# A change to a kernel

A Trainium2 kernel in raw Bass. Each change is traced through the code before it is run; then its result is given, and at the end why.

## The inputs

From the reference program:

~~~python
kernel_name = 'mk_flamingo_gated_d4_seqx_r8_8ae23c'
~~~

The reference program's inputs, by name, type and shape:

~~~text
x: float32 [128, 64, 128]
ctx_1024: float32 [128, 64, 128]
mask_BxS_ik0: int32 [128, 64]
mask_Bx1xSxS2_ik1: int32 [128, 1, 64, 64]
mask_BxS2_ik1: int32 [128, 64]
g_xattn: float32 [4]
g_ffn: float32 [4]
L0_xattn_igate_w: float32 [8, 384]
L0_xattn_igate_b: float32 [8]
L0_xattn_fgate_w: float32 [8, 384]
L0_xattn_fgate_b: float32 [8]
L0_xattn_norm_w: float32 [128]
L0_ffn_w1_w: float32 [512, 128]
L0_ffn_w1_s: float32 [512]
L0_ffn_w2_w: float32 [512, 128]
L0_ffn_w2_s: float32 [512]
L0_ffn_h1_w: float32 [512, 512]
L0_ffn_h1_s: float32 [512]
L0_ffn_h2_w: float32 [512, 512]
L0_ffn_h2_s: float32 [512]
L0_ffn_w3_w: float32 [128, 512]
L0_ffn_w3_s: float32 [128]
L1_xattn_wq: float32 [128, 128]
L1_xattn_bq: float32 [128]
L1_xattn_wk: float32 [128, 128]
L1_xattn_bk: float32 [128]
L1_xattn_wv: float32 [128, 128]
L1_xattn_bv: float32 [128]
L1_xattn_wo: float32 [128, 128]
L1_xattn_bo: float32 [128]
L1_ffn_w_gate: float32 [384, 128]
L1_ffn_w_up: float32 [384, 128]
L1_ffn_w_down: float32 [128, 384]
L2_xattn_W_out: float32 [128, 128]
L2_xattn_b_out: float32 [128]
L2_ffn_Wg: float32 [8, 128, 128]
L2_ffn_Wu: float32 [8, 128, 128]
L2_ffn_Wd: float32 [8, 128, 128]
L2_ffn_Wr: float32 [128, 8]
L2_ffn_temperature: float32 [1]
L3_xattn_Wq_w: float32 [128, 128]
L3_xattn_Wq_b: float32 [128]
L3_xattn_Wk_w: float32 [128, 128]
L3_xattn_Wk_b: float32 [128]
L3_ffn_wqkv: float32 [2, 128, 1536]
L3_ffn_q_scale: float32 [2, 64]
L3_ffn_k_scale: float32 [2, 64]
L3_ffn_wo: float32 [2, 512, 128]
L3_ffn_ln_g: float32 [2, 128]
L3_ffn_ln_b: float32 [2, 128]
L3_ffn_w1: float32 [2, 128, 682]
L3_ffn_b1: float32 [2, 682]
L3_ffn_w2: float32 [2, 341, 128]
L3_ffn_b2: float32 [2, 128]
~~~

## The kernel

This version passes the check below. Parts that the changes do not touch are left out, as marked.

~~~python
from contextlib import ExitStack
import numpy as np
import concourse.bass as bass
from concourse import mybir
F32 = mybir.dt.float32
BF16 = mybir.dt.bfloat16
I32 = mybir.dt.int32
I16 = mybir.dt.int16
ALU = mybir.AluOpType
ACT = mybir.ActivationFunctionType
AX = mybir.AxisListType.X
P = 128
S = 64
NB = 128
NT = NB * S // P
PAIRS = NT // 2
CH = 512
# ... lines 18 to 22 left out
def past(n):
    return n + 1
class Stage:
# ... lines 26 to 34 left out
    def sb(self, name, shape, dt=F32):
        return self.stack.enter_context(self.nc.sbuf_tensor(f"{self.name}_{name}", list(shape), dt))
    def two(self, name, shape, dt=F32):
        return [self.sb(f"{name}{j}", shape, dt) for j in range(2)]
    def sem(self, name):
        self.sems.append(self.nc.alloc_semaphore(f"{self.name}_{name}"))
        return self.sems[-1]
    def counter(self, name, start=1):
        sem = self.sem(name)
# ... lines 44 to 47 left out
def at(it, j, lag, work, pairs=PAIRS):
    pair, j = it + (j + lag) // 2, (j + lag) % 2
    if not isinstance(pair, int) or 0 <= pair < pairs:
        work(pair, j)
def steps(eng, step, pairs=PAIRS):
    for it in (-1, 0):
# ... lines 54 to 58 left out
    for it in (pairs - 1, pairs):
# ... lines 60 to 119 left out
def normed(dve, m, dst, t, src=None):
    src = m.X if src is None else src
    return dve.tensor_scalar(dst, src[:, t, :], m.mean[:, bass.ds(t, 1)], m.rstd[:, bass.ds(t, 1)],
                             ALU.subtract, ALU.mult)
def per_head(ap, h, w):
    return ap.rearrange("p (h w) -> p h w", h=h, w=w)
def spread_heads(ap, w):
    return ap[:, :, None].broadcast_to([ap.shape[0], ap.shape[1], w])
def repeat_heads(ap, h):
    return ap[:, None, :].broadcast_to([ap.shape[0], h, ap.shape[1]])
def gated_memory(nc, m, d):
    H, W = 8, 16
    KW = H * S
    with Stage(nc, "gates") as st:
        wq, wk, wv = st.sb("wq", [P, 2 * H]), st.sb("wk", [P, 2 * H]), st.sb("wv", [P, 2 * H])
# ... lines 135 to 222 left out
    with Stage(nc, "memory") as st:
        xn, qT, ctxT = st.two("xn", [P, P]), st.two("qT", [P, P]), st.two("ctxT", [P, P])
# ... lines 225 to 227 left out
        vd = st.two("vd", [P, 2, H // 2, 2, W + 1])
        dmat, cT = st.two("dmat", [P, H, S]), st.two("cT", [P, H // 2, P])
        top, low, den = st.two("top", [P, H]), st.two("low", [P, H]), st.two("den", [P, H])
# ... lines 231 to 235 left out
        ones_set = st.sem("ones_set")
# ... lines 237 to 279 left out
                    dve.tensor_reduce(top[j][:], z, AX, ALU.max).then_inc(e["max_done"][j], 1)
# ... lines 281 to 414 left out
                    dve.tensor_tensor(xs, xs, out[j][:], ALU.add).then_inc(n["added"][j], 1)
# ... lines 416 to 453 left out
        last = normed(dve, m, dst[:, t], first + t)
    return last
def feature_major(nc, m, name, dst, router=None, prefetch=()):
# ... lines 457 to 528 left out
        last = dve.bn_stats(m.S6[:, first + k, :], m.X[:, first + k, :])
    return last
def l0_ffn(nc, m, d, own):
    F = 4
    xnT = own.enter_context(nc.sbuf_tensor("l0f_xnT", [P, NT, P], F32))
# ... lines 534 to 541 left out
    with Stage(nc, "l0f") as st:
# ... lines 543 to 546 left out
        down, scaled_y, added = st.sem2("down"), st.sem2("scaled_y"), st.sem2("added")
# ... lines 548 to 610 left out
def l2_ffn(nc, m, d, own):
    E = 8
    LOWER, UPPER, CENTER = 0.5 - float(np.log(4.0 / 3.0)), 0.5, 1.0 / float(np.e)
    xnT = own.enter_context(nc.sbuf_tensor("l2f_xnT", [P, NT, P], F32))
# ... lines 615 to 684 left out
    with Stage(nc, "l2f") as st:
        gate, hid = st.two("gate", [P, 2, CH]), st.two("hid", [P, 2, CH])
        up, silued, hidden, down = (st.sem2(n) for n in ("up", "silued", "hidden", "down"))
        added = [st.counter(f"added{j}", TPC + 1) for j in range(2)]
# ... lines 689 to 691 left out
        with nc.Block() as block:
# ... lines 693 to 704 left out
            def _(pe):
                def expand(it, e, j):
                    x = xnT[:, bass.ds(it * 8 + 4 * j, TPC), :]
                    pe.wait_ge(added[j], used(it * E + e - 1))
# ... lines 709 to 734 left out
            def _(dve):
# ... lines 736 to 739 left out
                def add(it, e, j):
                    dve.wait_ge(down[j], past(it * E + e + 1))
                    dve.wait_ge(added[j], used(it * E + e))
                    for t in range(TPC):
                        tile = it * 8 + 4 * j + t
                        dve.scalar_tensor_tensor(m.X[:, tile, :], bank(j, e, 0)[:, t * P:t * P + P],
                                                 mix[:, tile, e:e + 1], m.X[:, tile, :],
                                                 ALU.mult, ALU.add).then_inc(added[j], 1)
                def measure(it, j):
                    dve.wait_ge(added[j], used(it * E + E))
# ... lines 750 to 765 left out
def attention16(nc, m, d, name, projected, gate_at):
    H, W = 16, 8
    E = H // 2
    G = E // 2
    n_pair = 2 * (W + 1)
    with Stage(nc, name) as st:
        wo, bo = st.sb("wo", [P, P]), st.sb("bo", [1, P])
        loads = [(wo[:], d[f"{name}_wo"]), (bo[:], d[f"{name}_bo"])]
        if projected:
            wq, wk, wv = st.sb("wq", [P, P]), st.sb("wk", [P, P]), st.sb("wv", [P, P])
# ... lines 776 to 781 left out
            xnT, kT = st.two("xnT", [P, P]), st.two("kT", [P, P])
# ... lines 783 to 790 left out
        vd = st.two("vd", [P, 2, E, 2, W + 1])
        prob, pT = st.two("prob", [P, H, S]), st.two("pT", [P, 2 * G, P])
        top, inv = st.two("top", [P, H]), st.two("inv", [P, H])
        o, oT = st.two("o", [P, P]), st.two("oT", [P, P])
        loaded, masked, ones_set = st.sem("loaded"), st.sem("masked"), st.sem("ones_set")
# ... lines 796 to 801 left out
        A, G0, F = [x[:] for x in m.A], [x[:, 0:CH] for x in m.B], [x[:, CH:2 * CH] for x in m.B]
        k_in = kT if projected else ctxT
        n_masked = 5 if projected else 3
        with nc.Block() as block:
            @block.sync
            def _(sp):
                for tile, src in loads:
                    sp.dma_start(tile, src).then_inc(loaded, 16)
# ... lines 810 to 819 left out
            def _(pool):
                for j in range(2):
                    for b in range(2):
                        pool.tensor_copy(vd[j][:, b, :, :, W], repeat_heads(m.half[:], E)).then_inc(ones_set, 1)
                with pool.Fori(0, PAIRS) as it:
                    for j in range(2):
# ... lines 826 to 829 left out
                        pool.wait_ge(scored[j], past(it))
# ... lines 831 to 843 left out
            def _(dve):
# ... lines 845 to 847 left out
                def keep_v(it, j):
                    dve.wait_ge(q_set[j], past(it + 1))
                    dve.wait_ge(mixed[j], past(it))
                    v = F[j][:, 2 * P:4 * P].rearrange("p (b g u w) -> p b g u w", b=2, g=E, u=2)
                    b_v = bv[:].rearrange("p (g u w) -> p g u w", g=E, u=2)
                    for u in range(2):
                        r = slice(u * S, u * S + S)
                        last = dve.tensor_tensor(vd[j][r, :, :, u, 0:W], v[r, :, :, u],
                                                 b_v[r, None, :, u].broadcast_to([S, 2, E, W]), ALU.add)
                    last.then_inc(values[j], 1)
                def shift(it, j):
                    s = per_head(A[j], H, S)
                    dve.wait_ge(scored[j], past(it + 1))
                    dve.tensor_reduce(top[j][:], s, AX, ALU.max).then_inc(max_done[j], 1)
                    dve.wait_ge(max_done[j], past(it + 1))
# ... lines 863 to 865 left out
                def outputs(it, j):
                    out = G0[j][:, 0:H * (W + 1)].rearrange("p (h w) -> p h w", h=H)
                    dve.wait_ge(mixed[j], past(it + 1))
                    dve.reciprocal(inv[j][:], out[:, :, W]).then_inc(inverted[j], 1)
                    dve.wait_ge(inverted[j], past(it + 1))
# ... lines 871 to 873 left out
                def update(it, j):
                    t = it * 2 + j
                    dve.wait_ge(out_done[j], past(it + 1))
                    dve.scalar_tensor_tensor(m.X[:, t, :], G0[j][:, P:2 * P],
                                             m.tanh_g[:, gate_at:gate_at + 1], m.X[:, t, :],
                                             ALU.mult, ALU.add).then_inc(added[j], 1)
                    dve.wait_ge(added[j], past(it + 1))
                    dve.bn_stats(m.S6[:, t, :], m.X[:, t, :])
                for j in range(2):
                    if projected:
                        dve.memset(vd[j][:, :, :, :, 0:W], 0.0).then_inc(masked, 1)
# ... lines 885 to 892 left out
                dve.wait_ge(ones_set, 4)
# ... lines 894 to 902 left out
            def _(act):
# ... lines 904 to 908 left out
                def copy_x(it, j):
                    act.wait_ge(turned[j], past(it + 1))
                    if projected:
                        act.wait_ge(proj[j], past(it))
                        act.copy(xnT[j][:], F[j][:, 0:P]).then_inc(copied[j], 1)
                    else:
                        act.wait_ge(scored[j], past(it))
                        keep_q(j, lambda dst, src, u: act.copy(dst, src)).then_inc(q_set[j], 1)
                def set_k(it, j):
                    act.wait_ge(turned[j], past(it + 1))
                    act.wait_ge(spread[j], past(it))
                    act.activation(kT[j][:], F[j][:, P:2 * P], ACT.Identity, bias=bk[:]).then_inc(k_set[j], 1)
                def set_q(it, j):
                    act.wait_ge(proj[j], past(it + 1))
                    act.wait_ge(scored[j], past(it))
# ... lines 924 to 934 left out
                def copy_p(it, j):
                    act.wait_ge(p_turned[j], past(it + 1))
                    act.wait_ge(mixed[j], past(it))
                    act.copy(pT[j][:], A[j].rearrange("p (g q) -> p g q", g=2 * G)).then_inc(p_copied[j], 1)
                def copy_o(it, j):
                    act.wait_ge(o_turned[j], past(it + 1))
                    act.wait_ge(out_done[j], past(it))
                    act.copy(oT[j][:], G0[j][:, 0:P]).then_inc(o_copied[j], 1)
# ... lines 943 to 955 left out
            def _(pe):
                def turn_x(it, j):
# ... lines 958 to 968 left out
                    pe.transpose(F[j][:, 0:P], xn[j][:], m.ident[:]).then_inc(turned[j], 1)
# ... lines 970 to 973 left out
                def scores(it, j):
                    pe.wait_ge(p_copied[j], past(it))
# ... lines 976 to 984 left out
                    last.then_inc(scored[j], 1)
# ... lines 986 to 991 left out
                def mix(it, j):
                    pe.wait_ge(p_copied[j], past(it + 1))
                    pe.wait_ge(values[j], past(it + 1))
                    pe.wait_ge(added[j], past(it))
# ... lines 996 to 1004 left out
                def turn_o(it, j):
                    pe.wait_ge(o_done[j], past(it + 1))
                    pe.transpose(G0[j][:, 0:P], o[j][:], m.ident[:]).then_inc(o_turned[j], 1)
                def project_o(it, j):
                    pe.wait_ge(o_copied[j], past(it + 1))
# ... lines 1010 to 1014 left out
                pe.wait_ge(ones_set, 4)
# ... lines 1016 to 1029 left out
def l3_xattn(nc, m, d, own):
    with Stage(nc, "l3x") as st:
# ... lines 1032 to 1035 left out
        xn, xnT, qT, kT = (st.two(n, [P, P]) for n in ("xn", "xnT", "qT", "kT"))
# ... lines 1037 to 1039 left out
        prob, pT = st.two("prob", [P, P]), st.two("pT", [P, P])
        top, total, inv = (st.two(n, [P, 1]) for n in ("top", "total", "inv"))
        loaded, masked, zeroed = st.sem("loaded"), st.sem("masked"), st.sem("zeroed")
        arrived = st.counter("arrived")
        (ctx_in, normed_x, turned, copied, proj, q_set, scored, times, plus, max_done, exped,
         p_turned, p_copied, mixed, inverted, gated, added) = (
            st.sem2(n) for n in ("ctx_in", "normed_x", "turned", "copied", "proj", "q_set", "scored",
                                 "times", "plus", "max_done", "exped", "p_turned", "p_copied", "mixed",
                                 "inverted", "gated", "added"))
        with nc.Block() as block:
            @block.sync
            def _(sp):
                for tile, src in loads:
                    sp.dma_start(tile[:], d[src]).then_inc(loaded, 16)
                parts = 8
                tiles = NT // parts
                with sp.Fori(0, parts) as part:
# ... lines 1057 to 1062 left out
                    for j in range(2):
                        sp.sem_inc(ctx_in[j], tiles // 2)
            @block.vector
            def _(dve):
# ... lines 1067 to 1069 left out
                def weigh(it, j):
                    t = it * 2 + j
                    dve.wait_ge(scored[j], past(it + 1))
                    dve.wait_ge(exped[j], past(it))
                    dve.tensor_tensor(score[j][:], m.B[j][:, 0:S], factor[:, t, :], ALU.mult).then_inc(times[j], 1)
# ... lines 1075 to 1077 left out
                    dve.tensor_reduce(top[j][:], score[j][:], AX, ALU.max, negate=True).then_inc(max_done[j], 1)
                def invert(it, j):
                    dve.wait_ge(exped[j], past(it + 1))
                    dve.reciprocal(inv[j][:], total[j][:]).then_inc(inverted[j], 1)
                    dve.wait_ge(inverted[j], past(it + 1))
                    dve.tensor_scalar(inv[j][:], inv[j][:], m.tanh_g[:, 3:4], None, ALU.mult).then_inc(gated[j], 1)
                def update(it, j):
# ... lines 1085 to 1087 left out
                    dve.scalar_tensor_tensor(m.X[:, t, :], m.B[j][:, 2 * P:3 * P], inv[j][:], m.X[:, t, :],
                                             ALU.mult, ALU.add).then_inc(added[j], 1)
                def measure(it, j):
                    dve.wait_ge(added[j], past(it + 1))
                    dve.bn_stats(m.S6[:, it * 2 + j, :], m.X[:, it * 2 + j, :])
                for j in range(2):
                    dve.memset(prob[j][:], 0.0).then_inc(zeroed, 1)
# ... lines 1095 to 1106 left out
            def _(act):
                def copy_x(it, j):
                    act.wait_ge(turned[j], past(it + 1))
                    act.wait_ge(proj[j], past(it))
                    act.copy(xnT[j][:], m.A[j][:, 0:P]).then_inc(copied[j], 1)
                def set_qk(it, j):
                    act.wait_ge(proj[j], past(it + 1))
                    act.wait_ge(scored[j], past(it))
                    act.activation(kT[j][:], m.A[j][:, P:2 * P], ACT.Identity, bias=bk[:])
                    act.activation(qT[j][:], m.A[j][:, 2 * P:3 * P], ACT.Identity, bias=bq[:]).then_inc(q_set[j], 1)
                def exps(it, j):
                    act.wait_ge(max_done[j], past(it + 1))
                    act.wait_ge(inverted[j], past(it))
# ... lines 1120 to 1125 left out
                def copy_p(it, j):
                    act.wait_ge(p_turned[j], past(it + 1))
                    act.wait_ge(mixed[j], past(it))
                    act.copy(pT[j][:], m.B[j][:, CH:CH + P]).then_inc(p_copied[j], 1)
# ... lines 1130 to 1138 left out
            def _(pe):
                def turn_x(it, j):
                    pe.wait_ge(normed_x[j], past(it + 1))
                    pe.wait_ge(q_set[j], past(it))
                    pe.transpose(m.A[j][:, 0:P], xn[j][:], m.ident[:]).then_inc(turned[j], 1)
# ... lines 1144 to 1148 left out
                def scores(it, j):
                    pe.wait_ge(q_set[j], past(it + 1))
                    pe.wait_ge(added[j], past(it))
# ... lines 1152 to 1154 left out
                    last.then_inc(scored[j], 1)
                def turn_p(it, j):
                    pe.wait_ge(exped[j], past(it + 1))
                    pe.transpose(m.B[j][:, CH:CH + P], prob[j][:], m.ident[:]).then_inc(p_turned[j], 1)
                def mix(it, j):
                    pe.wait_ge(p_copied[j], past(it + 1))
# ... lines 1161 to 1171 left out
def quantizer(nc, m, name, maxima, scale, inverse):
    with Stage(nc, name) as st:
        own, all_ = st.sb("own", [P, 1]), st.sb("all", [P, 1])
        own_max, all_max, step = st.sem("own_max"), st.sem("all_max"), st.sem("step")
        with nc.Block() as block:
            @block.vector
            def _(dve):
                dve.tensor_reduce(own[:], maxima, AX, ALU.max).then_inc(own_max, 1)
# ... lines 1180 to 1187 left out
def l1_ffn(nc, m, d, own):
    F = 3
    BLOCK = 32
    NBL = 3 * F * P // BLOCK
# ... lines 1192 to 1201 left out
    with Stage(nc, "l1f_w") as st:
        w, q = st.sb("w", [P, 3 * F * P]), st.sb("q", [P, 3 * F * P])
        big, inv = st.sb("big", [P, NBL]), st.sb("inv", [P, NBL])
        loaded, step, turned, ready = st.sem("loaded"), st.sem("step"), st.sem("turned"), st.sem("ready")
        with nc.Block() as block:
# ... lines 1207 to 1210 left out
            def _(dve):
                blocks = lambda x: x[:].rearrange("p (n k) -> p n k", k=BLOCK)
# ... lines 1213 to 1226 left out
                dve.tensor_tensor(blocks(q), blocks(q), spread_heads(big[:], BLOCK), ALU.mult).then_inc(ready, 1)
# ... lines 1228 to 1237 left out
    with Stage(nc, "l1f_xmax") as st:
        ends = st.sb("ends", [P, 2, NT])
        found = st.sem("found")
        spread_mean = m.mean[:, None, :].broadcast_to([P, 2, NT])
        spread_rstd = m.rstd[:, None, :].broadcast_to([P, 2, NT])
        with nc.Block() as block:
            @block.vector
            def _(dve):
                dve.tensor_reduce(ends[:, 0], m.X[:], AX, ALU.max)
                dve.tensor_reduce(ends[:, 1], m.X[:], AX, ALU.min).then_inc(found, 1)
# ... lines 1248 to 1253 left out
    with Stage(nc, "l1f_x") as st:
# ... lines 1255 to 1258 left out
        with nc.Block() as block:
# ... lines 1260 to 1283 left out
            def _(act):
# ... lines 1285 to 1288 left out
                def copy_x(it, j):
                    act.wait_ge(turned[j], past(it + 1))
                    act.copy(xT[:, bass.ds(it * 8 + 4 * j, TPC), :], bank[j]).then_inc(copied[j], 1)
# ... lines 1292 to 1336 left out
    with Stage(nc, "l1f_ug") as st:
# ... lines 1338 to 1342 left out
        with nc.Block() as block:
# ... lines 1344 to 1370 left out
            def _(dve):
                def keep(c, o, rounded_in, src, dst, kept):
                    dve.wait_ge(rounded_in, done(c, o))
                    dve.tensor_scalar(tokens(dst, o, c), src[:, o], -ROUND, 32767.0, ALU.add, ALU.min).then_inc(kept, 1)
# ... lines 1375 to 1386 left out
                def find(c, o):
                    dve.wait_ge(times[o], past(c + 1))
                    dve.tensor_reduce(maxima[:, 0, bass.ds(c * F + o, 1)], h[:, o], AX, ALU.max,
# ... lines 1390 to 1408 left out
    def small(name, *ops):
        with Stage(nc, name) as st:
            step = st.sem("step")
            with nc.Block() as block:
                @block.vector
                def _(dve):
                    for n, op in enumerate(ops):
# ... lines 1416 to 1424 left out
    with Stage(nc, "l1f_h") as st:
        sig, h, hr, prod = (st.sb(n, [P, F, CH]) for n in ("sig", "h", "hr", "prod"))
# ... lines 1427 to 1429 left out
        with nc.Block() as block:
# ... lines 1431 to 1446 left out
            def _(dve):
# ... lines 1448 to 1466 left out
                def find(c, o):
                    dve.wait_ge(product, done(c, o))
                    dve.tensor_reduce(maxima[:, 0, bass.ds(c * F + o, 1)], prod[:, o], AX, ALU.max,
# ... lines 1470 to 1489 left out
    with Stage(nc, "l1f_down") as st:
        prod, oq = st.two("prod", [P, F, CH]), st.two("oq", [P, F, CH])
        multiplied, rounded, quantized, down, added = (
            st.sem2(n) for n in ("multiplied", "rounded", "quantized", "down", "added"))
        with nc.Block() as block:
            @block.vector
            def _(dve):
# ... lines 1497 to 1505 left out
                def update(it, j):
                    xs = m.X[:, bass.ds(it * 8 + 4 * j, TPC), :]
                    dve.wait_ge(down[j], past(it + 1))
                    dve.scalar_tensor_tensor(xs, banks[j][0].rearrange("p (t w) -> p t w", t=TPC), m.tanh_g[:, 5:6], xs,
                                             ALU.mult, ALU.add).then_inc(added[j], 1)
                    dve.wait_ge(added[j], past(it + 1))
# ... lines 1512 to 1530 left out
            def _(pe):
                def contract(it, j):
                    pe.wait_ge(quantized[j], past(it + 1))
                    pe.wait_ge(added[j], past(it))
# ... lines 1535 to 1537 left out
                                             wT[:, 2 * F + o], start=(o == 0), stop=(o == F - 1))
                    last.then_inc(down[j], 1)
                def step(it, j):
                    at(it, j, 0, contract, CHUNK_PAIRS)
                steps(pe, step, CHUNK_PAIRS)
HEADS3, W3 = 8, 64
INNER = HEADS3 * W3
HID3 = int(P * 4 * 2 / 3)
PARTS3 = [(n, min(P, HID3 - n)) for n in range(0, HID3, P)]
def local_attention(nc, m, d, y, layer):
    G = HEADS3 // 2
    with Stage(nc, f"la{layer}") as st:
        wq, wk, wv = (st.sb(n, [P, INNER]) for n in ("wq", "wk", "wv"))
        wo = st.sb("wo", [P, G, P])
        cos, sin = st.sb("cos", [P, 2, W3]), st.sb("sin", [P, 2, W3])
        by, by_swapped = st.sb("by", [P, 2, W3]), st.sb("by_swapped", [P, 2, W3])
        half_power = st.sb("half_power", [P, 2 * HEADS3])
# ... lines 1555 to 1589 stand in the diff
                for tile, src in loads:
                    sp.dma_start(tile[:], src).then_inc(loaded, 16)
            @block.scalar
            def _(act):
                def copy_y(it, j):
                    act.wait_ge(y_turned[j], past(it))
                    act.copy(ys[j][:], y[:, it * 2 + j, :]).then_inc(y_copied[j], 1)
# ... lines 1597 to 1606 stand in the diff
                    act.activation(sq[j][:, 0], F0[j], ACT.Square)
                    act.activation(sq[j][:, 1], F1[j], ACT.Square).then_inc(squared[j], 1)
# ... lines 1609 to 1633 stand in the diff
                    at(it, j, -1, copy_p)
                    at(it, j, 2, copy_h)
                    at(it, j, 0, exps)
                    at(it, j, 2, squares)
                    at(it, j, 1, values)
                    at(it, j, -1, copy_o)
                steps(act, step)
            @block.vector
            def _(dve):
                def lengths(it, j):
                    dve.wait_ge(squared[j], past(it + 1))
                    dve.wait_ge(rooted[j], past(it))
                    dve.tensor_reduce(length[j][:], sq[j][:].rearrange("p n (h w) -> p (n h) w", h=HEADS3), AX,
                                      ALU.add).then_inc(summed[j], 1)
                    dve.wait_ge(summed[j], past(it + 1))
                    dve.tensor_scalar(length[j][:], length[j][:], 1e-24, None, ALU.max).then_inc(floored[j], 1)
                def normalize(it, j):
                    dve.wait_ge(rooted[j], past(it + 1))
                    dve.wait_ge(qk_turned[j], past(it))
                    for n, src in enumerate((F0[j], F1[j])):
                        last = dve.tensor_tensor(per_head(qk[j][:, n], HEADS3, W3), per_head(src, HEADS3, W3),
                                                 spread_heads(rlen[j][:, n * HEADS3:(n + 1) * HEADS3], W3), ALU.mult)
                    last.then_inc(scaled[j], 1)
                def cosines(it, j):
                    dve.wait_ge(scaled[j], past(it + 1))
                    dve.wait_ge(rotated[j], past(it))
                    heads = lambda x: x.rearrange("p n (h w) -> p n h w", h=HEADS3)
# ... lines 1661 to 1705 stand in the diff
                    at(it, j, -1, outputs)
                    at(it, j, 2, lengths)
                    at(it, j, -2, add)
# ... lines 1709 to 1717 stand in the diff
                    for j in range(2):
                        pool.wait_ge(floored[j], past(it + 1))
                        pool.wait_ge(scaled[j], past(it))
                        pool.tensor_tensor(rlen[j][:], length[j][:], half_power[:], ALU.pow).then_inc(rooted[j], 1)
                        x = qk[j][:].rearrange("p n (h w) -> p n h w", h=HEADS3)
                        z = sq[j][:].rearrange("p n (h w) -> p n h w", h=HEADS3)
                        along = lambda w: sin[:, :, None, w].broadcast_to([P, 2, HEADS3, w.stop - w.start])
                        lo, hi = slice(0, W3 // 2), slice(W3 // 2, W3)
                        pool.wait_ge(scaled[j], past(it + 1))
                        pool.tensor_tensor(z[:, :, :, lo], x[:, :, :, hi], along(lo), ALU.mult)
                        pool.tensor_tensor(z[:, :, :, hi], x[:, :, :, lo], along(hi), ALU.mult).then_inc(sined[j], 1)
                        pool.wait_ge(sined[j], past(it + 1))
                        pool.wait_ge(cosed[j], past(it + 1))
                        pool.tensor_tensor(qk[j][:], turned[j][:], sq[j][:], ALU.add).then_inc(rotated[j], 1)
            @block.tensor
            def _(pe):
                def turn_y(it, j):
                    pe.wait_ge(y_copied[j], past(it + 1))
                    pe.wait_ge(q_copied[j], past(it))
                    pe.matmul(F0[j][0:S, 0:P], ys[j][:, 0:P // 2], m.ident[:], start=True, stop=True)
                    pe.matmul(F0[j][S:P, 0:P], ys[j][:, P // 2:P], m.shift[:], start=True, stop=True)\
# ... lines 1739 to 1753 stand in the diff
                    pe.wait_ge(v_kept[j], past(it + 1))
                    for n, dst in enumerate((F0[j], F1[j])):
                        for g in range(G):
# ... lines 1757 to 1789 stand in the diff
                    for g in range(G):
                        last = pe.transpose(G0[j][:, g * P:g * P + P], o[j][:, g * P:g * P + P], m.ident[:])
                    last.then_inc(o_turned[j], 1)
                def project(it, j):
                    pe.wait_ge(o_copied[j], past(it + 1))
                    for g in range(G):
# ... lines 1796 to 1802 stand in the diff
                    at(it, j, -2, project)
                    at(it, j, 2, turn_y)
                    at(it, j, 0, scores)
                    at(it, j, 2, make_qk)
                    at(it, j, -1, mix)
                    at(it, j, 1, make_v)
                    at(it, j, -1, turn_o)
                steps(pe, step)
def gated_gelu(nc, m, d, y, layer):
    with Stage(nc, f"gg{layer}") as st:
        F = len(PARTS3)
        w1, w2 = st.sb("w1", [P, 2 * HID3]), st.sb("w2", [P, F, P])
        b1, b2 = st.sb("b1", [P, 2, F]), st.sb("b2", [1, P])
        lg, lb = st.sb("lg", [P, 1]), st.sb("lb", [P, 1])
        loads = [(w1, "l3f_w1"), (w2, "l3f_w2"), (b1, "l3f_b1"), (b2, "l3f_b2"), (lg, "l3f_lg"), (lb, "l3f_lb")]
        half_power = st.sb("half_power", [P, TPC])
        h, hT = st.two("h", [P, TPC, P]), st.two("hT", [P, CH])
        stats = st.two("stats", [P, TPC, 6])
        mean, delta, var, rstd = (st.two(n, [P, TPC]) for n in ("mean", "delta", "var", "rstd"))
        gate, hid = st.two("gate", [P, F, CH]), st.two("hid", [P, F, CH])
        loaded, ready = st.sem("loaded"), st.sem("ready")
        (moved, h_set, stat, parts, terms, aggregated, rooted, normed_h, turned, copied, up, gelued, hidden, down, added) = (
            st.sem2(n) for n in ("moved", "h_set", "stat", "parts", "terms", "aggregated", "rooted", "normed_h", "turned",
                                 "copied", "up", "gelued", "hidden", "down", "added"))
        A0, A1 = [x[:, 0:CH] for x in m.A], [x[:, CH:2 * CH] for x in m.A]
        B0, B1 = [x[:, 0:CH] for x in m.B], [x[:, CH:2 * CH] for x in m.B]
        up_bank = lambda j, o: (A0, A1)[o % 2][j]
        gate_bank = lambda j, o: (B0, B1)[o % 2][j]
        with nc.Block() as block:
            @block.sync
            def _(sp):
                for tile, src in loads:
                    sp.dma_start(tile[:], d[src][layer]).then_inc(loaded, 16)
            @block.vector
            def _(dve):
# ... lines 1838 to 1874 left out
                def add(it, j):
                    dve.wait_ge(down[j], past(it + 1))
                    ty = y[:, bass.ds(it * 8 + 4 * j, TPC), :]
                    dve.tensor_tensor(ty, ty, A1[j].rearrange("p (t w) -> p t w", t=TPC), ALU.add)\
                       .then_inc(added[j], 1)
# ... lines 1880 to 1898 left out
            def _(act):
                def copy_h(it, j):
                    act.wait_ge(turned[j], past(it + 1))
                    act.wait_ge(hidden[j], past(it * F))
                    act.activation(hT[j][:], B0[j], ACT.Identity, scale=lg[:], bias=lb[:]).then_inc(copied[j], 1)
                def gelus(it, j):
                    for o, (_, k) in enumerate(PARTS3):
# ... lines 1906 to 1914 left out
            def _(pe):
# ... lines 1916 to 1919 left out
                def turn(it, j):
                    pe.wait_ge(normed_h[j], past(it + 1))
                    for t in range(TPC):
                        last = pe.transpose(B0[j][:, t * P:t * P + P], h[j][:, t], m.ident[:])
                    last.then_inc(turned[j], 1)
                def expand(it, j):
                    pe.wait_ge(copied[j], past(it + 1))
                    pe.wait_ge(added[j], past(it))
                    for o, (n, k) in enumerate(PARTS3):
                        if o >= 2:
                            pe.wait_ge(hidden[j], past(it * F + o - 1))
                        pe.matmul(up_bank(j, o)[0:k], w1[:, n:n + k], hT[j][:], start=True, stop=True)
                        pe.matmul(gate_bank(j, o)[0:k], w1[:, HID3 + n:HID3 + n + k], hT[j][:],
                                  start=True, stop=True).then_inc(up[j], 1)
                def contract(it, j):
                    pe.wait_ge(hidden[j], past(it * F + F))
                    for t in range(TPC):
                        dst = A1[j][:, t * P:t * P + P]
                        pe.matmul(dst, m.ones_row[:], b2[:], start=True, stop=False)
                        for o, (_, k) in enumerate(PARTS3):
                            last = pe.matmul(dst, hid[j][0:k, o, t * P:t * P + P], w2[0:k, o],
# ... lines 1941 to 1949 left out
def l3_ffn(nc, m, d, own):
# ... lines 1951 to 1961 left out
    with Stage(nc, "l3f_out") as st:
        with nc.Block() as block:
            @block.vector
            def _(dve):
                with dve.Fori(0, NCH) as it:
                    for xs, ys in ((m.X[:, bass.ds(it * TPC, TPC), :], y[:, bass.ds(it * TPC, TPC), :]),):
                        dve.scalar_tensor_tensor(xs, ys, m.tanh_g[:, 7:8], xs, ALU.mult, ALU.add)
class Memory:
    def __init__(self, nc, ctx):
        def sb(name, shape, dt=F32):
            return ctx.enter_context(nc.sbuf_tensor(name, list(shape), dt))
# ... lines 1973 to 1975 left out
        self.ident, self.ident_bf = sb("ident", [P, P]), sb("ident_bf", [P, P], BF16)
# ... lines 1977 to 1980 left out
        self.causal, self.causal_bf = sb("causal", [P, S]), sb("causal_bf", [P, S], BF16)
        self.half = sb("half", [P, 2])
# ... lines 1983 to 1986 left out
        self.A = [ctx.enter_context(nc.psum_tensor(f"A{j}", [P, 1024], F32)) for j in range(2)]
        self.B = [ctx.enter_context(nc.psum_tensor(f"B{j}", [P, 1024], F32)) for j in range(2)]
def store(nc, m, d):
    with Stage(nc, "store") as st:
        stored = st.sem("stored")
# ... lines 1992 to 2028 left out
def rotary_tables():
    f = np.float32
    half = np.arange(0, W3, 2, dtype=f)
# ... lines 2032 to 2039 left out
    both = lambda t: np.ascontiguousarray(np.tile(np.stack([t * scale, t / scale], axis=1), (2, 1, 1)).astype(f))
# ... lines 2041 to 2058 left out
def more_layout(d, v, rows, T):
# ... lines 2060 to 2078 left out
    keys = np.broadcast_to(v["mask_BxS2_ik1"].reshape(NT, 2, 1, S), (NT, 2, S, S))
# ... lines 2080 to 2116 left out
~~~

## The check

Each version is built for the chip and then run in the instruction-level simulator with its race detector on. The run must end, and the outputs must be finite and agree with the reference within bounds. A version can fail by a data race, a semaphore race, a deadlock, NaN or inf, wrong values, a read of memory that it has not written, or a refusal by the build. The simulator fills memory that was never written with NaN and refuses most reads of bytes that still belong to an earlier tile.

## Change 1, to the kernel above

~~~diff
--- before.py
+++ after.py
@@ -1555,35 +1555,32 @@
         loads = [(wq, d["l3f_wq"][layer]), (wk, d["l3f_wk"][layer]), (wv, d["l3f_wv"][layer]),
                  (wo, d["l3f_wo"][layer]), (cos, d["c_cos"]), (sin, d["c_sin"]), (by, d["l3f_scale"][layer]),
                  (by_swapped, d["l3f_scale_swapped"][layer])]
-        ys, hT, hT2 = st.two("ys", [P, P]), st.two("hT", [P, P]), st.two("hT2", [P, 2, 2, S])
+        ys, hT = st.two("ys", [P, P]), st.two("hT", [P, P])
         sq, qk, turned = (st.two(n, [P, 2, INNER]) for n in ("sq", "qk", "turned"))
         length, rlen = st.two("length", [P, 2 * HEADS3]), st.two("rlen", [P, 2 * HEADS3])
         qT = st.two("qT", [P, G, P])
-        kd = st.two("kd", [P, G, 2, 2, S])
-        vd = st.two("vd", [P, 2, G, 2, W3 + 1])
-        prob, pT = st.two("prob", [P, HEADS3, S]), st.two("pT", [P, G, P])
+        kT = st.two("kT", [P, G, P])
+        vd = st.two("vd", [P, 2, G, W3 + 1])
+        prob, pT = st.two("prob", [P, G, 2, S]), st.two("pT", [P, G, P])
         top, inv = st.two("top", [P, HEADS3]), st.two("inv", [P, HEADS3])
         o, oT = st.two("o", [P, INNER]), st.two("oT", [P, G, P])
         loaded, ready, ones_set = st.sem("loaded"), st.sem("ready"), st.sem("ones_set")
+        tiles_ready = st.sem("tiles_ready")
         (y_copied, y_turned, h_copied, qk_made, squared, summed, floored, rooted, scaled, v_made, v_kept,
-         cosed, sined, rotated, qk_turned, q_copied, k_kept_low, k_kept_high, scored, max_done,
+         cosed, sined, rotated, qk_turned, q_copied, k_copied, scored, max_done,
          shifted, exped, p_turned, p_copied, mixed, inverted, o_done, o_turned, o_copied, out_done, added) = (
             st.sem2(n) for n in ("y_copied", "y_turned", "h_copied", "qk_made", "squared", "summed", "floored",
                                  "rooted", "scaled", "v_made", "v_kept", "cosed", "sined",
-                                 "rotated", "qk_turned", "q_copied", "k_kept_low", "k_kept_high", "scored",
+                                 "rotated", "qk_turned", "q_copied", "k_copied", "scored",
                                  "max_done", "shifted", "exped", "p_turned", "p_copied", "mixed", "inverted",
                                  "o_done", "o_turned", "o_copied", "out_done", "added"))
         F0, F1 = [x[:, 0:CH] for x in m.A], [x[:, CH:2 * CH] for x in m.A]
         G0, G1 = [x[:, 0:CH] for x in m.B], [x[:, CH:2 * CH] for x in m.B]
         blocks = lambda x: x.rearrange("p (g q) -> p g q", g=G)
-        def keep_v(eng_copy, j, u):
-            r = slice(u * S, u * S + S)
-            for b, src in enumerate((F0[j], F1[j])):
-                last = eng_copy(vd[j][r, b, :, u, 0:W3], src.rearrange("p (g u w) -> p g u w", g=G, u=2)[r, :, u])
-            return last
-        def keep_k(eng_copy, j, u):
-            r = slice(u * S, u * S + S)
-            return eng_copy(kd[j][r, :, :, u], F1[j].rearrange("p (g b k) -> p g b k", g=G, b=2)[r])
+        both = [x[:].rearrange("p (u c) -> p u c", u=2) for x in m.B]
+        sim = [x[:, :, 0:G * S].rearrange("p u (g k) -> p u g k", g=G) for x in both]
+        half = [x[:, :, G * S:CH] for x in both]
+        out = [x[:, :, 0:G * (W3 + 1)].rearrange("p u (g w) -> p u g w", g=G) for x in both]
         with nc.Block() as block:
             @block.sync
             def _(sp):
@@ -1597,10 +1594,7 @@
                 def copy_h(it, j):
                     act.wait_ge(y_turned[j], past(it + 1))
                     act.wait_ge(v_made[j], past(it))
-                    act.copy(hT[j][:], F0[j][:, 0:P])
-                    for b in range(2):
-                        last = act.copy(hT2[j][:, b], repeat_heads(F0[j][:, b * S:b * S + S], 2))
-                    last.then_inc(h_copied[j], 1)
+                    act.copy(hT[j][:], F0[j][:, 0:P]).then_inc(h_copied[j], 1)
                 def squares(it, j):
                     act.wait_ge(qk_made[j], past(it + 1))
                     act.wait_ge(rotated[j], past(it))
@@ -1609,25 +1603,25 @@
                 def values(it, j):
                     act.wait_ge(v_made[j], past(it + 1))
                     act.wait_ge(mixed[j], past(it))
-                    keep_v(act.copy, j, 0)
-                    keep_v(act.copy, j, 1).then_inc(v_kept[j], 1)
+                    act.copy(vd[j][:, :, :, 0:W3], F0[j].rearrange("p (b g w) -> p b g w", b=2, g=G))\
+                       .then_inc(v_kept[j], 1)
                 def copy_qk(it, j):
                     act.wait_ge(qk_turned[j], past(it + 1))
                     act.wait_ge(scored[j], past(it))
                     act.copy(qT[j][:], blocks(F0[j])).then_inc(q_copied[j], 1)
-                    keep_k(act.copy, j, 1).then_inc(k_kept_high[j], 1)
+                    act.copy(kT[j][:], blocks(F1[j])).then_inc(k_copied[j], 1)
                 def exps(it, j):
                     act.wait_ge(shifted[j], past(it + 1))
                     act.activation(prob[j][:], prob[j][:], ACT.Exp, scale=8.0).then_inc(exped[j], 1)
                 def copy_p(it, j):
                     act.wait_ge(p_turned[j], past(it + 1))
                     act.wait_ge(mixed[j], past(it))
-                    act.copy(pT[j][:], blocks(G1[j])).then_inc(p_copied[j], 1)
+                    act.copy(pT[j][:].rearrange("p (n g) q -> p n (g q)", n=2), half[j]).then_inc(p_copied[j], 1)
                 def copy_o(it, j):
                     act.wait_ge(o_turned[j], past(it + 1))
                     act.wait_ge(out_done[j], past(it))
                     act.copy(oT[j][:], blocks(G0[j])).then_inc(o_copied[j], 1)
-                act.wait_ge(ones_set, 8)
+                act.wait_ge(ones_set, 2)
                 def step(it, j):
                     at(it, j, 2, copy_y)
                     at(it, j, 0, copy_qk)
@@ -1661,45 +1655,38 @@
                     dve.tensor_tensor(heads(turned[j][:]), heads(qk[j][:]),
                                       cos[:, :, None, :].broadcast_to([P, 2, HEADS3, W3]), ALU.mult)\
                        .then_inc(cosed[j], 1)
-                def keys(it, j):
-                    dve.wait_ge(qk_turned[j], past(it + 1))
-                    dve.wait_ge(scored[j], past(it))
-                    keep_k(dve.tensor_copy, j, 0).then_inc(k_kept_low[j], 1)
                 def shift(it, j):
                     dve.wait_ge(scored[j], past(it + 1))
-                    dve.tensor_reduce(top[j][:], per_head(G0[j], HEADS3, S), AX, ALU.max).then_inc(max_done[j], 1)
+                    dve.tensor_reduce(top[j][:].rearrange("p (u g) -> p u g", u=2), sim[j], AX, ALU.max)\
+                       .then_inc(max_done[j], 1)
                     dve.wait_ge(max_done[j], past(it + 1))
                     dve.wait_ge(p_turned[j], past(it))
-                    dve.tensor_tensor(prob[j][:], per_head(G0[j], HEADS3, S), spread_heads(top[j][:], S),
+                    tops = top[j][:].rearrange("p (u g) -> p u g", u=2)[:, :, :, None].broadcast_to([P, 2, G, S])
+                    dve.tensor_tensor(prob[j][:].rearrange("p g u k -> p u g k"), sim[j], tops,
                                       ALU.subtract).then_inc(shifted[j], 1)
                 def outputs(it, j):
-                    outs = [[x[j][:, 0:4 * (W3 + 1)].rearrange("p (h w) -> p h w", h=4) for x in (G0, G1)]
-                        for j in range(2)]
                     dve.wait_ge(mixed[j], past(it + 1))
-                    for n in range(2):
-                        last = dve.reciprocal(inv[j][:, 4 * n:4 * n + 4], outs[j][n][:, :, W3])
-                    last.then_inc(inverted[j], 1)
+                    dve.reciprocal(inv[j][:].rearrange("p (u g) -> p u g", u=2), out[j][:, :, :, W3])\
+                       .then_inc(inverted[j], 1)
                     dve.wait_ge(inverted[j], past(it + 1))
                     dve.wait_ge(o_turned[j], past(it))
-                    for n in range(2):
-                        last = dve.tensor_tensor(per_head(o[j][:], HEADS3, W3)[:, 4 * n:4 * n + 4],
-                                                 outs[j][n][:, :, 0:W3],
-                                                 spread_heads(inv[j][:, 4 * n:4 * n + 4], W3), ALU.mult)
+                    for u in range(2):
+                        last = dve.tensor_tensor(o[j][:].rearrange("p (g u w) -> p g u w", g=G, u=2)[:, :, u],
+                                                 out[j][:, u, :, 0:W3],
+                                                 spread_heads(inv[j][:, u * G:u * G + G], W3), ALU.mult)
                     last.then_inc(o_done[j], 1)
                 def add(it, j):
                     t = it * 2 + j
                     dve.wait_ge(out_done[j], past(it + 1))
                     dve.tensor_tensor(y[:, t, :], y[:, t, :], G1[j][:, 0:P], ALU.add).then_inc(added[j], 1)
                 for j in range(2):
-                    dve.memset(kd[j][:], 0.0).then_inc(ones_set, 1)
-                    dve.memset(vd[j][:, :, :, :, 0:W3], 0.0).then_inc(ones_set, 1)
+                    dve.memset(vd[j][:, :, :, W3:W3 + 1], 1.0).then_inc(ones_set, 1)
                 dve.wait_ge(loaded, 16 * len(loads))
                 dve.tensor_tensor(cos[:], cos[:], by[:], ALU.mult).then_inc(ready, 1)
                 dve.tensor_tensor(sin[:], sin[:], by_swapped[:], ALU.mult).then_inc(ready, 1)
-                dve.wait_ge(ones_set, 8)
+                dve.wait_ge(ones_set, 2)
                 dve.wait_ge(ready, 3)
                 def step(it, j):
-                    at(it, j, 0, keys)
                     at(it, j, 1, normalize)
                     at(it, j, 0, shift)
                     at(it, j, 1, cosines)
@@ -1709,9 +1696,6 @@
                 steps(dve, step)
             @block.gpsimd
             def _(pool):
-                for j in range(2):
-                    for b in range(2):
-                        pool.tensor_copy(vd[j][:, b, :, :, W3], repeat_heads(m.half[:], G)).then_inc(ones_set, 1)
                 pool.memset(half_power[:], -0.5).then_inc(ready, 1)
                 pool.wait_ge(ready, 3)
                 with pool.Fori(0, PAIRS) as it:
@@ -1739,15 +1723,17 @@
                       .then_inc(y_turned[j], 1)
                 def make_qk(it, j):
                     pe.wait_ge(h_copied[j], past(it + 1))
-                    pe.wait_ge(k_kept_low[j], past(it))
-                    pe.wait_ge(k_kept_high[j], past(it))
+                    pe.wait_ge(k_copied[j], past(it))
                     pe.matmul(F0[j], hT[j][:], wq[:], start=True, stop=True)
                     pe.matmul(F1[j], hT[j][:], wk[:], start=True, stop=True).then_inc(qk_made[j], 1)
                 def make_v(it, j):
                     pe.wait_ge(scaled[j], past(it + 1))
-                    for b, dst in enumerate((F0[j], F1[j])):
-                        last = pe.matmul(dst, hT2[j][:, b].rearrange("p u k -> p (u k)"), wv[:],
-                                         start=True, stop=True)
+                    for b in range(2):
+                        for u in range(2):
+                            last = pe.matmul(F0[j][u * S:u * S + S, b * G * W3:(b + 1) * G * W3],
+                                             hT[j][:, b * S:b * S + S],
+                                             wv[:].rearrange("p (g u w) -> p g u w", g=G, u=2)[:, :, u],
+                                             start=True, stop=True)
                     last.then_inc(v_made[j], 1)
                 def turn_qk(it, j):
                     pe.wait_ge(rotated[j], past(it + 1))
@@ -1757,33 +1743,35 @@
                             last = pe.transpose(dst[:, g * P:g * P + P], qk[j][:, n, g * P:g * P + P], m.ident[:])
                     last.then_inc(qk_turned[j], 1)
                 def scores(it, j):
-                    pe.wait_ge(o_copied[j], past(it))
-                    pe.matmul(G0[j], m.ident_bf[:], repeat_heads(m.causal_bf[:], HEADS3), start=True, stop=False)
+                    pe.wait_ge(added[j], past(it))
+                    for u in range(2):
+                        pe.matmul(both[j][:, u, 0:G * S], m.ident_bf[:], repeat_heads(m.causal_bf[:], G),
+                                  start=True, stop=False)
                     pe.wait_ge(q_copied[j], past(it + 1))
-                    pe.wait_ge(k_kept_low[j], past(it + 1))
-                    pe.wait_ge(k_kept_high[j], past(it + 1))
-                    for b in range(2):
-                        for g in range(G):
-                            last = pe.matmul(G0[j][b * S:b * S + S, g * P:g * P + P], qT[j][:, g, b * S:b * S + S],
-                                             kd[j][:, g, b].rearrange("p u k -> p (u k)"), start=False,
-                                             stop=(g == G - 1))
+                    pe.wait_ge(k_copied[j], past(it + 1))
+                    pe.sem_inc(tiles_ready, 1)
+                    for g in range(G):
+                        for b in range(2):
+                            for u in range(2):
+                                r = slice(u * S, u * S + S)
+                                last = pe.matmul(sim[j][b * S:b * S + S, u, g], qT[j][r, g, b * S:b * S + S],
+                                                 kT[j][r, g, b * S:b * S + S], start=False, stop=(g == G - 1))
                     last.then_inc(scored[j], 1)
                 def turn_p(it, j):
                     pe.wait_ge(exped[j], past(it + 1))
-                    pe.wait_ge(added[j], past(it))
-                    p = prob[j][:].rearrange("p h k -> p (h k)")
                     for g in range(G):
-                        last = pe.transpose(G1[j][:, g * P:g * P + P], p[:, g * P:g * P + P], m.ident[:])
+                        last = pe.transpose(half[j][:, g // 2, g % 2 * P:g % 2 * P + P],
+                                            prob[j][:, g].rearrange("p u k -> p (u k)"), m.ident[:])
                     last.then_inc(p_turned[j], 1)
                 def mix(it, j):
                     pe.wait_ge(p_copied[j], past(it + 1))
-                    n = 2 * (W3 + 1)
-                    for b in range(2):
-                        for g in range(G):
-                            dst = (G0, G1)[g // 2][j]
-                            last = pe.matmul(dst[b * S:b * S + S, g % 2 * n:g % 2 * n + n],
-                                             pT[j][:, g, b * S:b * S + S],
-                                             vd[j][:, b, g].rearrange("p u w -> p (u w)"), start=True, stop=True)
+                    pe.sem_inc(tiles_ready, 1)
+                    for g in range(G):
+                        for b in range(2):
+                            for u in range(2):
+                                r = slice(u * S, u * S + S)
+                                last = pe.matmul(out[j][b * S:b * S + S, u, g], pT[j][r, g, b * S:b * S + S],
+                                                 vd[j][r, b, g], start=True, stop=True)
                     last.then_inc(mixed[j], 1)
                 def turn_o(it, j):
                     pe.wait_ge(o_done[j], past(it + 1))
@@ -1796,7 +1784,7 @@
                         last = pe.matmul(G1[j][:, 0:P], oT[j][:, g], wo[:, g], start=(g == 0), stop=(g == G - 1))
                     last.then_inc(out_done[j], 1)
                 pe.wait_ge(loaded, 16 * len(loads))
-                pe.wait_ge(ones_set, 8)
+                pe.wait_ge(ones_set, 2)
                 def step(it, j):
                     at(it, j, 0, turn_qk)
                     at(it, j, -1, turn_p)
~~~

### Trace

1. The diff, hunk by hunk.
 - Allocations: `hT2` goes, `kd` becomes `kT` [P,G,P], `vd` shrinks to [P,2,G,W3+1] and `prob` becomes [P,G,2,S]. `tiles_ready` is new, `k_copied` replaces the two `k_kept` pairs, and the views `both`, `sim`, `half`, `out` cover m.B.
 - Scalar: `copy_h`, `values`, `copy_qk`, `copy_p` each become plain copies; `ones_set` is awaited at 2.
 - Vector: `keys` goes; `shift` and `outputs` use the new views; the memsets now put 1.0 in column W3.
 - Gpsimd: the copies of `m.half` go.
 - Tensor, projections: `make_qk` waits on `k_copied`; `make_v` issues four matmuls into F0.
 - Tensor, attention: `scores` waits on `added` in place of `o_copied`; `turn_p` loses its `added` wait; `scores` and `mix` use 64-row operands; `ones_set` is awaited at 2.

2. Allocations. `hT2` (256 floats a partition, twice) goes, `kd` shrinks from 1024 floats to 512 for `kT`, and `vd` halves. SBUF use falls, so no space sum is due. PSUM stays m.A and m.B.

3. Do the value bytes land properly? `make_v` writes `F0[j][u*S:u*S+S, b*256:(b+1)*256]` from `hT[:, b*S:b*S+S]` and the u heads of `wv`. Partition u*64+k, column b*256+g*64+w holds head 2g+u of batch b. `values` reads that as "(b g w)" into `vd[:, b, g, 0:64]`. Column 64 is the DVE memset. Two memsets give `ones_set` 2, which scalar, vector and tensor each await. The four outputs have full K and `start=True` on disjoint columns or quadrants, and nothing accumulates. It closes.

4. Do reads of F0 and F1 still precede their overwrites? `copy_qk` reads F0 then F1 on the scalar queue. `turn_y` waits `q_copied` before F0, and `make_qk` waits `k_copied` before F1. `turn_qk` waits `rotated` and `v_kept`. The `hT` overwrite waits `v_made[j], past(it)`, raised after both of its readers. No gap appears.

5. Can two row tiles meet in a bank? The Trainium skill's PSUM page says different row tiles may not write one bank at once. `both` splits the 1024 columns into 512-column banks by u. Scores for u=0 read rows 0-63 and write bank 0; u=1 reads rows 64-127 and writes bank 1. `mix` uses the same split. b selects the column tile, which may share a bank. `tiles_ready` has increments but no wait among the printed lines.

6. Accumulation. The causal matmul uses `start=True` on columns 0:256 of each bank and all 128 partitions, setting their bits. The score matmuls use `start=False` and add there. `turn_p` touches columns 256:512 only after `exped`, and `mix` (4*65=260 columns, overlapping 256:260) only after `p_copied`. The four `start=True` groups of `mix` are single matmuls. Values hold.

7. Layout of probabilities. `sim` [P,2,4,64] goes into `prob` viewed "p u g k", so `prob[:, g]` is (u k). The transpose puts u*64+k on partitions, matching `vd[r, b, g]`. `half[:, g // 2, ...]` matches `pT` as "(n g)". `outputs` writes `o` as (g u w), which is the head order. All agree.

8. Now the moved wait. The old `scores` waited `o_copied[j], past(it)`; the new one has `pe.wait_ge(added[j], past(it))`. `past(n)` is n+1 and `counter` has start=1, consistent with consumers waiting `past(it + 1)` for the current trip. So `past(it)` asks for the add of pair it-1 at the same j. Is that add reachable before the vector engine needs these scores?

9. The vector step order, from the diff's context and the printed lines: `normalize` 1, `shift` 0, `cosines` 1, `outputs` -1, `lengths` 2, `add` -2. `at` sends lag -2 to pair it-1 with the same j. So `add(it-1, j)` is traced in step (it, j), after `shift(it, j)`.

10. First trips for j=0.
 - Step (0,0): `scores(0,0)` waits `added[0]` >= 1, the start value, and passes. `scored[0]` becomes 2. `shift(0,0)` waits 2 and passes. `add` would be pair -1, so `at` skips it.
 - Step (1,0): tensor issues `turn_qk(1,0)`, `turn_p` for tile 1, `project(0,0)`, `turn_y`, then `scores(1,0)`, which waits `added[0]` >= 2. The only increment of `added[0]` is in `add(0,0)`.
 - `add(0,0)` sits in vector step (1,0), behind `shift(1,0)`, whose first line is `dve.wait_ge(scored[j], past(it + 1))`, that is `scored[0]` >= 3. That third value comes from `last.then_inc(scored[j], 1)` at the end of `scores(1,0)`.

11. Can the circle be opened elsewhere? Could `add(0,0)` be traced in an earlier step? Its tile is 0, and lag -2 gives tile 0 only at it=1, j=0. Could the vector engine go past `shift`'s wait? The Trainium skill's PSUM page calls its queue strict FIFO, and the wait stands ahead of `add` in its stream. No other printed line raises `scored` or `added`. Left-out lines of `steps` could only call `step` in order, and both instructions are in one call of the vector `step`.

12. Why did the former lines not circle? `o_copied[j]` for tile 0 was raised by `copy_o` at lag -1, in step (0,1), independent of `shift(1,0)`. The `added` wait stood in `turn_p` at lag -1, so tile 2's transpose in step (1,1) asked for an add from step (1,0), already behind it. Putting the wait in `scores` brings it a step earlier, onto the wrong side of `shift`.

13. Middle and last trips have the same form: `scores(it,j)` needs `add(it-1,j)`, which stands behind `shift(it,j)`. The stop comes at the third tile of the first such layer, on every schedule, before any of that layer's later results exist. Bank use, layouts and `ones_set` counts all closed. The forecast is a hang: tensor stuck on `added[0]` and vector stuck on `scored[0]`.

Verdict before the run: it deadlocks (chance of passing: 3 in 100).

### Result

The version deadlocked.

~~~text
DeadlockException: Deadlock detected!
simulate(): machine quiescent with 12 timeline(s) still parked — deadlock:
  Core 0: PE waits for DVE, DVE waits for PE.
  The program has branches, so an instruction said to be still to come may never run.
  Core 0: PE is stuck at I-9905 (Matmult, kernel.py:1748): la0_added0 (Sem162) is 1 and must be >= 2. DVE I-9604 (TensorTensor, kernel.py:1681) would add 1, but comes 14 instructions after I-9583, where DVE is stuck; 2 more instructions would add to it.
  Core 0: DVE is stuck at I-9583 (TensorReduce, kernel.py:1660): la0_scored0 (Sem138) is 2 and must be >= 3. PE I-9925 (Matmult, kernel.py:1757) would add 1, but comes 18 instructions after I-9905, where PE is stuck; 1 more instruction would add to it.
  Core 0: ACT is stuck at I-9425 (Activation, kernel.py:1615): la0_shifted0 (Sem142) is 2 and must be >= 3. DVE I-9586 (TensorTensor, kernel.py:1665) would add 1, but comes 2 instructions after I-
~~~

## Trying a fix

Step 10 found this circle. `scores` is stuck on `la0_added0`, 1 where 2 is needed; `shift` is stuck on `la0_scored0`, 2 where 3 is needed, with `add` 14 instructions behind. The new wait guards bank 1, so `add` must move ahead of `shift`. The ACT line is cut.

~~~diff
--- before.py
+++ after.py
@@ -1689,9 +1689,9 @@
                 def step(it, j):
                     at(it, j, 1, normalize)
+                    at(it, j, -2, add)
                     at(it, j, 0, shift)
                     at(it, j, 1, cosines)
                     at(it, j, -1, outputs)
                     at(it, j, 2, lengths)
-                    at(it, j, -2, add)
                 steps(dve, step)
             @block.gpsimd
~~~

`project` at lag -2 precedes `scores` on the tensor queue and needs only `copy_o` from the previous step. `add` can therefore finish before `shift` waits for the new scores, and `scores` receives its count. The new risk is another circle through `turn_qk` or `turn_p`, but their inputs also come from earlier steps. No count, buffer or bank changes. What remains is a race or wrong value that the early stop hid; the printed waits appear to cover the banks. Chance of passing: 88 in 100.

The patched version passed the check.

The run confirms that moving `add` ahead of `shift` ends the deadlock, with no race, unwritten read or wrong value behind it in the simulator; the patched version was not run on a chip. The patch cures the fault and takes back no part of change 1. It adds no order that the kept wait in `scores` does not already ask for: `scored` of a tile now comes only after `add` two tiles back.

## Why change 1 failed

Each engine takes its instructions in order, so a wait can be met only if the increment it asks for has no instruction ahead of it that depends on the waiter. The rule follows from the issue order in the code and its semaphore counts; the Trainium skill's PSUM page states that the vector queue is strict FIFO. Before the change, `o_copied` in `scores` and the later `added` wait in `turn_p` kept the order open. The same unmeetable waits would hang a chip (not run).

The trace in hindsight. Steps 8 to 11 decided it. Two statements need correction, and neither changes the forecast. Step 10 says "The only increment of `added[0]` is in `add(0,0)`"; the message counts 2 more instructions that would add to it, behind the same stop. Step 6 counts "four `start=True` groups of `mix`"; its loops over g, b and u issue sixteen single matmuls. Step 8 rested partly on left-out lines: `counter` prints `start=1`, but `sem2` is not printed; the message's value of 1 bears it out. Step 11 rested partly on the unseen body of `steps`; the stuck instructions bear out the order. The bank, layout and accumulation checks in steps 3 to 7 are not touched by this deadlock. The patched version alters none of those lines, and it passed the simulator.

To carry over. When a wait moves to an earlier stage of a lagged pipeline, find the step in which its producer is issued on the other engine, and check that no wait issued before it there depends on the waiting instruction.
